# A change to a kernel

A Trainium2 kernel in raw Bass. Each change is traced through the code before it is run; then its result is given, and at the end why.

## The inputs

From the reference program:

~~~python
kernel_name = 'mk_xattn_ffn_d1_seqx_r8_ae4e09'
~~~

The reference program's inputs, by name, type and shape:

~~~text
x: float32 [8, 128, 128]
ctx_1024: float32 [8, 128, 128]
L0_xattn_wq: float32 [128, 128]
L0_xattn_bq: float32 [128]
L0_xattn_wk: float32 [128, 128]
L0_xattn_bk: float32 [128]
L0_xattn_wv: float32 [128, 128]
L0_xattn_bv: float32 [128]
L0_xattn_wo: float32 [128, 128]
L0_xattn_bo: float32 [128]
L0_ffn_norm_scale: float32 [128]
L0_ffn_gate_w: float32 [32, 128]
L0_ffn_gate_b: float32 [32]
L0_ffn_w1: float32 [32, 256, 128]
L0_ffn_b1: float32 [32, 256]
L0_ffn_w2: float32 [32, 128, 128]
L0_ffn_b2: float32 [32, 128]
~~~

## The kernel

This version passes the check below. Parts that the changes do not touch are left out, as marked.

~~~python
from contextlib import ExitStack
import numpy as np
import concourse.bass as bass
from concourse import mybir
F32 = mybir.dt.float32
BF16 = mybir.dt.bfloat16
I32 = mybir.dt.int32
U32 = mybir.dt.uint32
ALU = mybir.AluOpType
ACT = mybir.ActivationFunctionType
AX = mybir.AxisListType
P = 128
B = 8
D = 128
H = 16
DK = D // H
G = 4
HP = H // 2
E = 32
# ... lines 20 to 36 stand in the diff
    p = np.arange(P)
    c[:, C_ID:C_ID + P] = np.eye(P)
    c[:, C_TRI:C_TRI + P] = p[:, None] < p[None, :]
    c[:, C_IOTA:C_IOTA + E] = np.arange(E)
    c[:, C_BASE:C_BASE + E] = TOK * np.arange(E)
# ... lines 42 to 52 stand in the diff
    def sem(name):
        return ctx.enter_context(nc.semaphore(name))
# ... lines 55 to 61 stand in the diff
        yT_all = sb("yT_all", [P, B, P])
        yc = sb("yc", [P, 2, 2, P])
# ... lines 64 to 67 left out
        sc_sb = sb("sc_sb", [P, D])
        gate_sb = sb("gate_sb", [P, E])
# ... lines 70 to 81 stand in the diff
        small_rows = sb("small_rows", [P, NB], BF16)
        tri_bf = sb("tri_bf", [P, P], BF16)
        id_bf = sb("id_bf", [P, P], BF16)
        sel = sb("sel", [P, HP, P], BF16)
# ... lines 86 to 92 stand in the diff
        ve1 = sb("ve1", [P, B])
# ... lines 94 to 96 left out
        parts = sb("parts", [P, 2, H, 8, DK], BF16)
        res = sb("res", [P, 2, H, DK])
        qk_sb = sb("qk_sb", [P, 2, 2, HP, P], BF16)
        v_ext = sb("v_ext", [P, 2, H, 32])
# ... lines 101 to 105 left out
        pT = sb("pT", [P, 2, 2, HP // 2, P])
# ... lines 107 to 123 left out
        rows = sb("rows", [P, 2, K, ROW])
# ... lines 125 to 127 left out
        top_all = sb("top_all", [P, B, K])
        ew = sb("ew", [P, B, K])
        sw = sb("sw", [P, B])
        rsw = sb("rsw", [P, B])
        w_all = sb("w_all", [P, B, K])
        hot = sb("hot", [P, K, E])
        m_bf = sb("m_bf", [P, E], BF16)
        m_sum = sb("m_sum", [P, E], BF16)
# ... lines 136 to 160 stand in the diff
        glu = sb("glu", [P, 2, 2, FF])
        lin = sb("lin", [P, 2, 2, FF])
        sg = sb("sg", [P, 2, 2, FF])
        gs = sb("gs", [P, 2, 2, FF])
        hid = sb("hid", [P, 2, 2, FF])
        hidT = sb("hidT", [P, 2, 2, P])
        y_sb = sb("y_sb", [P, U, 2, D])
        dest = sb("dest", [P, U, 2], U32)
# ... lines 169 to 175 stand in the diff
        bank = [scores[0][:, 0:512], scores[0][:, 512:1024], scores[1][:, 0:512], scores[1][:, 512:1024]]
        bank += [ctx.enter_context(nc.psum_tensor(f"bank{i}", [P, 512], F32))[:, :] for i in range(4, 8)]
# ... lines 178 to 181 left out
        cst_ld = sem("cst_ld")
        sbias_ld = sem("sbias_ld")
        wqkv_ld = sem("wqkv_ld")
        ln_ld = sem("ln_ld")
# ... lines 186 to 192 stand in the diff
        rows_zero = sem("rows_zero")
# ... lines 194 to 200 left out
        xbo_done = sem("xbo_done")
# ... lines 202 to 213 stand in the diff
        kpart_done = sem("kpart_done")
# ... lines 215 to 243 left out
        ve2_done = sem("ve2_done")
# ... lines 245 to 251 stand in the diff
        g_done = sem("g_done")
# ... lines 253 to 275 left out
        cnt_mm = sem("cnt_mm")
        plan_step = sem("plan_step")
        diag_done = sem("diag_done")
        plan_mm = sem("plan_mm")
        tab_done = sem("tab_done")
        inv_done = sem("inv_done")
        aside_done = sem("aside_done")
        xt_ld = [sem(f"xt_ld{i}") for i in range(U)]
        xtT_mm = sem("xtT_mm")
# ... lines 285 to 293 left out
        y_mm = sem("y_mm")
        ysb_done = sem("ysb_done")
        dest_done = sem("dest_done")
        code_done = sem("code_done")
# ... lines 298 to 315 left out
        def pair_steps(fn, engine):
            for i in range(U):
                fn(0, i, True, True, i >= 2, i >= 3)
            for i in range(U):
                fn(1, i, True, True, True, True)
            with engine.Fori(2, PAIRS // U - 1) as n:
                for i in range(U):
                    fn(n, i, True, True, True, True)
            for i in range(U):
                fn(PAIRS // U - 1, i, i < U - 1, True, True, True)
            for i in range(3):
                fn(PAIRS // U, i, False, False, i < 2, True)
        def from_slot(n, i, q):
            return not isinstance(n, int) or U * n + i >= q
        def table(engine, kind, row, start, count, top):
            _, vals = nc.values_load_multi_w_load_instructions(
                tab[0:1, row, bass.ds(start, count)], engines=(kind,), min_val=0, max_val=top,
                skip_runtime_bounds_check_because="the plan clamps the expert to E-1 and the row to the expert's")
            return list(vals)
# ... lines 335 to 347 left out
        def _(sp):
            sp.dma_start(sb_row[:, :], small_b).then_inc(sbias_ld, 16)
            x_rows = x.rearrange("(b p) d -> p b d", p=P)
            ctx_rows = ctxT.rearrange("i (b t) -> i b t", b=B)
            sp.dma_start(x_sb[:, 0:4, :], x_rows[:, 0:4]).then_inc(x_ld[0], 16)
            sp.dma_start(x_sb[:, 4:8, :], x_rows[:, 4:8]).then_inc(x_ld[1], 16)
            sp.dma_start(cst[:, :], consts).then_inc(cst_ld, 16)
            sp.dma_start(wkv_sb[:, :], wkvT).then_inc(wqkv_ld, 16)
            sp.dma_start(wq_sb[:, :], wqT).then_inc(wqkv_ld, 16)
            sp.dma_start(cT_all[:, 0:2, :], ctx_rows[:, 0:2]).then_inc(c_ld[0], 16)
            sp.wait_ge(ssplit, 5)
            sp.wait_ge(rows_zero, 1)
            sp.dma_start(small_rows[0:3, :], sb_part[0:1, :, :]).then_inc(sbias_out, 16)
            sp.dma_start(cT_all[:, 2:8, :], ctx_rows[:, 2:8]).then_inc(c_ld[1], 16)
# ... lines 362 to 370 stand in the diff
                sp.dma_start(yc[:, r % 2, 0, :], yT_all[:, r, :]).then_inc(yc_ld[r % 2], 16)
                sp.dma_start(yc[:, r % 2, 1, :], cT_all[:, r, :]).then_inc(yc_ld[r % 2], 16)
            def count_sent(r):
                sp.wait_ge(sent[r % 2], 16 * K * (r // 2 + 1))
# ... lines 375 to 377 left out
            for b in range(B):
                if b in (5, 6):
                    sp.wait_ge(proj_mm, b - 1)
# ... lines 381 to 413 stand in the diff
            for b in order:
                src = returned[0:K * TOK, :].rearrange("(k b p) d -> b p k d", k=K, p=P)
                sp.dma_start(fin[:, b, :, :], src[b]).then_inc(fin_ld[b], 16)
            for b in (2, 3, 4, 0, 1, 5, 6, 7):
                sp.wait_ge(acc_done[b], K)
                sp.dma_start(out[b * P:(b + 1) * P, :], acc[:, b, :]).then_inc(out_st, 16)
# ... lines 420 to 426 stand in the diff
            pool.memset(mx_part[:, :, :], 0.0).then_inc(pool_set, 1)
            pool.memset(rows[:, :, :, :], 0.0).then_inc(pool_set, 1)
# ... lines 429 to 435 stand in the diff
                pool.wait_ge(ve1_done, h + 1)
# ... lines 437 to 439 left out
            pool.wait_ge(x_ld[1], 16)
# ... lines 441 to 446 stand in the diff
                        out=routed, out_offset=bass.IndirectOffsetOnAxis(ap=pos[:, par, k:k + 1], axis=0),
                        in_=rows[:, par, k, :], in_offset=None).then_inc(sent[par], 16)
            def step(n, par, a, b, c, p):
                t = 2 * n + par
                if c:
                    pool.wait_ge(sent_rows[par], n)
                    pool.sem_inc(pool_turn, 1)
                    code = cst[:, bass.ds(C_CODE + K * (t - 2), K)]
                    pool.tensor_copy(rows[:, par, :, D], code).then_inc(code_set, 1)
                    pool.wait_ge(rank_mm, t - 1)
                    pool.tensor_tensor(m_sum[:, :], m_sum[:, :], m_bf[:, :], ALU.add).then_inc(msum_done, 1)
# ... lines 458 to 468 left out
            def pstep(n, i, xin, work, mid, end):
                if end:
                    q, buf = U * n + i, (i + 1) % U
                    pool.wait_ge(ysb_done, q - 2)
                    pool.wait_ge(dest_done, q - 2)
                    pool.sem_inc(pool_turn, 1)
                    for h in range(2):
                        pool.indirect_dma_start(
                            out=returned,
                            out_offset=bass.IndirectOffsetOnAxis(ap=dest[:, buf, h:h + 1], axis=0),
                            in_=y_sb[:, buf, h, :], in_offset=None).then_inc(back[buf], 16)
# ... lines 480 to 495 left out
        def _(act):
            act.dma_start(bo_sb[:, :], bo.to_broadcast([P, D])).then_inc(ln_ld, 16)
            act.dma_start(sc_sb[:, :], scale.to_broadcast([P, D])).then_inc(ln_ld, 16)
            act.dma_start(gb_sb[:, :], gate_b.to_broadcast([P, E])).then_inc(ln_ld, 16)
            def copy(dst, src):
                return act.activation(dst, src, ACT.Copy)
            for h in range(2):
                act.wait_ge(yT_mm, h + 1)
                copy(yT_all[:, 4 * h:4 * h + 4, :], bank[h]).then_inc(yT_done, 1)
            def project_out(r, par):
# ... lines 506 to 512 stand in the diff
                act.wait_ge(st_mm[half], t)
                act.activation(pT[:, half, :, :, :], scores[half][:, :].rearrange("p (j i s) -> p j i s", j=2, i=HP // 2),
                               ACT.Exp, scale=float(DK) ** -0.5).then_inc(exp_done[half], 1)
            def step(n, par, a, b, c, p):
                t = 2 * n + par
                if b:
                    act.wait_ge(m_turn_mm, t)
                    copy(mT_sb[:, :], m_turned).then_inc(mT_done, 1)
                if a:
                    act.wait_ge(k_mm, t + 1)
                    copy(qk_sb[:, par, 1, :, :], turned[0].rearrange("p (i s) -> p i s", i=HP)).then_inc(k_done, 1)
# ... lines 524 to 542 left out
            def pstep(n, i, xin, work, mid, end):
                q, par = U * n + i, i % 2
                if xin:
                    act.wait_ge(xtT_mm, q + 2)
                    copy(xtT[:, 1 - par, :, :], bank[5 - par][:, 0:2 * P]).then_inc(xtT_done, 1)
                if mid:
                    act.wait_ge(hidT_mm, q - 1)
                    copy(hidT[:, par, :, :], bank[6 + par][:, 0:2 * P]).then_inc(hidT_done, 1)
                if end:
                    buf = (i + 1) % U
                    act.wait_ge(y_mm, q - 2)
                    if from_slot(n, i, U + 3):
                        act.wait_ge(back[buf], 32 * (n if i == U - 1 else n - 1))
                    copy(y_sb[:, buf, :, :], bank[3 - par][:, 0:2 * D]).then_inc(ysb_done, 1)
                if work:
                    act.wait_ge(glu_done, q + 1)
                    act.activation(sg[:, par, :, :], glu[:, par, :, :], ACT.Sigmoid, scale=ALPHA).then_inc(sg_done, 1)
# ... lines 560 to 563 left out
            for b in range(ACT_ROWS):
                act.wait_ge(fin_ld[b], 16)
                for k in range(K):
                    ins = act.activation(weighed_sb[:, b, k, :], fin[:, b, k, :], ACT.Copy, scale=w_all[:, b, k:k + 1])
                ins.then_inc(weighed, 1)
        @block.tensor
        def _(pe):
# ... lines 571 to 576 left out
            for b in range(B):
                if b % 4 == 0:
                    pe.wait_ge(y_done, b + 4)
                ins = pe.transpose(bank[b // 4][:, (b % 4) * P:(b % 4 + 1) * P], y_all[:, b, :], ident)
# ... lines 581 to 592 left out
            def turn_parts(par_bank, which):
                for i in range(HP):
                    src = parts[:, which, 2 * i:2 * i + 2, :, :].rearrange("p h s d -> p (h s d)")
                    ins = pe.transpose(turned[par_bank][:, i * P:(i + 1) * P], src, id_bf[:, :])
# ... lines 597 to 599 left out
            def scores_half(half, par):
                for l in range(HP // 2):
                    for jj in range(2):
                        i = HP // 2 * half + l
                        ins = pe.matmul(scores[half][:, 512 * jj + P * l:512 * jj + P * l + P],
                                        split_head(par, 0, i, jj), split_head(par, 1, i, jj), start=True, stop=True)
                ins.then_inc(s_mm[half], 1)
            def shifted_half(half, par):
                for l in range(HP // 2):
                    for jj in range(2):
                        i = HP // 2 * half + l
                        dst = scores[half][:, 512 * jj + P * l:512 * jj + P * l + P]
                        pe.matmul(dst, sel[64 * jj:64 * jj + 64, i, :], mT_sb[64 * jj:64 * jj + 64, :],
                                  start=True, stop=False)
                        ins = pe.matmul(dst, split_head(par, 1, i, jj), split_head(par, 0, i, jj),
                                        start=False, stop=True)
                ins.then_inc(st_mm[half], 1)
            def weigh_values(half, par):
                for g in range(2 * half, 2 * half + 2):
                    for j in range(G):
                        h = G * g + j
                        ins = pe.matmul(bank[7][32 * j:32 * j + 32, g * P:(g + 1) * P], v_ext[:, par, h, :],
                                        pT[:, half, h % 2, h // 2 - HP // 2 * half, :], start=True, stop=True)
                return ins
            def step(n, par, a, b, c, p):
# ... lines 625 to 686 left out
                if b:
# ... lines 688 to 690 left out
                    for g in range(G):
                        ins = pe.transpose(bank[4][:, g * P:(g + 1) * P], oT[:, g, :], ident)
# ... lines 693 to 710 left out
            pe.wait_ge(const_set, 6)
# ... lines 712 to 781 stand in the diff
                dve.tensor_copy(dst[:, 0, :], src).then_inc(done, 1)
                dve.wait_ge(done, 1)
                dve.tensor_tensor(mid[:, 0, :], src, dst[:, 0, :], ALU.subtract).then_inc(done, 1)
                dve.wait_ge(done, 2)
                dve.tensor_copy(dst[:, 1, :], mid[:, 0, :]).then_inc(done, 1)
                dve.wait_ge(done, 3)
                dve.tensor_tensor(mid[:, 1, :], mid[:, 0, :], dst[:, 1, :], ALU.subtract).then_inc(done, 1)
                dve.wait_ge(done, 4)
                dve.tensor_copy(dst[:, 2, :], mid[:, 1, :]).then_inc(done, 1)
            dve.memset(ones_bf[:, :], 1.0).then_inc(const_set, 1)
            dve.memset(three_bf[:, :], 0.0).then_inc(three_set, 1)
# ... lines 793 to 806 left out
            for b in range(B):
                dve.wait_ge(rs1_done, b // 4 + 1)
                dve.tensor_scalar(y_all[:, b, :], x_sb[:, b, :], mv1[:, b, 0:1], rs1[:, b:b + 1],
                                  ALU.subtract, ALU.mult).then_inc(y_done, 1)
            dve.wait_ge(cst_ld, 16)
            dve.tensor_copy(id_bf[:, :], ident).then_inc(const_set, 1)
            dve.tensor_copy(tri_bf[:, :], cst[:, C_TRI:C_TRI + P]).then_inc(const_set, 1)
            dve.tensor_scalar(sel[:, :, :], cst[:, C_IOTA:C_IOTA + HP, None].to_broadcast([P, HP, P]),
                              cst[:, C_PAIR:C_PAIR + 1], None, ALU.is_equal).then_inc(const_set, 1)
            dve.memset(ones_f[:, :], 1.0).then_inc(const_set, 1)
            dve.memset(ones_e[:, :], 1.0).then_inc(const_set, 1)
# ... lines 818 to 824 stand in the diff
            def third_part(which, second, slots, done):
                dve.tensor_tensor(parts[:, which, :, slots, :], res[:, which, :, None, :].to_broadcast([P, H, 2, DK]),
                                  parts[:, which, :, second, :], ALU.subtract).then_inc(done, 1)
            def row_max(half):
                return dve.tensor_reduce(mx[:, :, HP // 2 * half:HP // 2 * (half + 1)],
                                         scores[half][:, :].rearrange("p (j i t) -> p j i t", j=2, i=HP // 2),
                                         AX.X, ALU.max).then_inc(max_done, 1)
            def step(n, par, a, b, c, p):
# ... lines 833 to 865 left out
                if c:
                    dve.bn_stats(st2[:, :], x2[:, bass.ds(t - 2, 1), :]).then_inc(st2_done, 1)
                    dve.wait_ge(st2_done, t - 1)
                if a:
                    dve.wait_ge(p2_done, 2 * t + 2)
                    third_part(0, slice(3, 5), slice(6, 8), qpart_done)
                if c:
                    dve.bn_aggr(mv2[:, :], st2[:, :]).then_inc(mv2_done, 1)
                    dve.wait_ge(mv2_done, t - 1)
                    dve.tensor_scalar(ve2[:, :], mv2[:, 1:2], 1.0 + EPS, EPS * EPS, ALU.mult, ALU.add).then_inc(ve2_done, 1)
                    dve.scalar_tensor_tensor(out=tmp[:, :], in0=x2[:, bass.ds(t - 2, 1), :], scalar=mv2[:, 0:1],
                                             in1=sc_sb[:, :], op0=ALU.subtract, op1=ALU.mult).then_inc(tmp_done, 1)
# ... lines 878 to 891 stand in the diff
                    dve.wait_ge(g_done, t - 1)
# ... lines 893 to 895 left out
                    dve.tensor_copy(top_all[:, bass.ds(t - 2, 1), :], top[:, 0:K]).then_inc(keep_done, 1)
                    dve.max_index(topi[:, :], top[:, :], g_sb[:, :]).then_inc(topi_done, 1)
                    dve.wait_ge(topi_done, t - 1)
                    dve.tensor_tensor(hot[:, :, :], cst[:, None, C_IOTA:C_IOTA + E].to_broadcast([P, K, E]),
                                      topi[:, 0:K, None].to_broadcast([P, K, E]), ALU.is_equal).then_inc(hot_done, 1)
# ... lines 901 to 924 left out
                if c:
                    dve.wait_ge(plhot_done, t - 1)
                    with nc.allow_low_precision(reason="row numbers below 2**15 are exact"):
                        dve.tensor_reduce(pos[:, par, :], pl_hot[:, :, :], AX.X, ALU.add).then_inc(pos_done, 1)
                if b:
                    dve.wait_ge(rden_done, t)
                    dve.tensor_tensor(on[:, :].rearrange("p (h d) -> p h d", h=H), o16[:, :, 0:DK],
                                      rden[:, :, :].to_broadcast([P, H, DK]), ALU.mult).then_inc(on_done, 1)
            steps(step, dve)
            dve.wait_ge(keep_done, B)
# ... lines 935 to 987 stand in the diff
                if end:
                    buf = (i + 1) % U
                    if from_slot(n, i, U + 3):
                        dve.wait_ge(back[buf], 32 * (n if i == U - 1 else n - 1))
                    dve.wait_ge(code_done, q - 2)
                    dve.sem_inc(dve_turn, 1)
# ... lines 994 to 1000 stand in the diff
                    dve.tensor_scalar(glu[:, par, :, :], hb[:, :, 0:FF], LIMIT, None, ALU.min).then_inc(glu_done, 1)
                    dve.tensor_scalar(lin[:, par, :, :], hb[:, :, FF:2 * FF], LIMIT, -LIMIT, ALU.min,
                                      ALU.max).then_inc(lin_done, 1)
                    dve.wait_ge(sg_done, q + 1)
                    dve.tensor_tensor(gs[:, par, :, :], glu[:, par, :, :], sg[:, par, :, :], ALU.mult).then_inc(gs_done, 1)
                    dve.wait_ge(gs_done, q + 1)
                    if from_slot(n, i, 2):
                        dve.wait_ge(hidT_mm, q - 1)
                    dve.scalar_tensor_tensor(out=hid[:, par, :, :], in0=lin[:, par, :, :], scalar=1.0,
                                             in1=gs[:, par, :, :], op0=ALU.add, op1=ALU.mult).then_inc(hid_done, 1)
# ... lines 1011 to 1027 left out
            dve.tensor_tensor(c3[:, :], mv3[:, :, 0], rs3[:, :], ALU.mult).then_inc(a3_done, 1)
            dve.wait_ge(a3_done, 2)
            for b in range(B):
                dve.tensor_scalar(xr[:, b, :], x2[:, b, :], a3[:, b:b + 1], c3[:, b:b + 1],
                                  ALU.mult, ALU.subtract).then_inc(xr_done, 1)
            for bs in ([2, 3], [4, 5], [6, 7]):
                weighted_sum(dve, bs)
def kernel(x, ctx_1024, L0_xattn_wq, L0_xattn_bq, L0_xattn_wk, L0_xattn_bk, L0_xattn_wv, L0_xattn_bv,
           L0_xattn_wo, L0_xattn_bo, L0_ffn_norm_scale, L0_ffn_gate_w, L0_ffn_gate_b, L0_ffn_w1, L0_ffn_b1,
           L0_ffn_w2, L0_ffn_b2):
# ... lines 1038 to 1045 stand in the diff
        "wqT": np.asarray(L0_xattn_wq).T,
        "wkvT": np.concatenate([np.asarray(L0_xattn_wk).T, np.asarray(L0_xattn_wv).T], axis=1),
        "small_b": np.concatenate([np.asarray(v) for v in (L0_xattn_bq, L0_xattn_bk, L0_xattn_bv)]).reshape(1, NB),
# ... lines 1049 to 1057 stand in the diff
    nc = bacc.Bacc("TRN2", target_bir_lowering=False, num_devices=1)
    args = {k: nc.dram_tensor(f"in_{k}", v.shape, mybir.dt.from_np(v.dtype), kind="ExternalInput").ap()
            for k, v in arrays.items()}
    out = nc.dram_tensor("out_0", (TOK, D), F32, kind="ExternalOutput").ap()
    build(nc, out=out, **args)
    r = run_bass_kernel_spmd(nc, [{f"in_{k}": v for k, v in arrays.items()}], core_ids=[0])
    return r.results[0]["out_0"].reshape(B, P, D)
~~~

## The check

Each version is built for the chip and then run in the instruction-level simulator with its race detector on. The run must end, and the outputs must be finite and agree with the reference within bounds. A version can fail by a data race, a semaphore race, a deadlock, NaN or inf, wrong values, a read of memory that it has not written, or a refusal by the build. The simulator fills memory that was never written with NaN and refuses most reads of bytes that still belong to an earlier tile.

## Change 1, to the kernel above

~~~diff
--- before.py
+++ after.py
@@ -20,17 +20,22 @@
 K = 4
 FF = 128
 TOK = B * P
-TILES = 64
+C = 64
+FIRST = E // 2
+UNITS = 64
+TILES = FIRST + UNITS // 2
 PAIRS = TILES // 2
+WB = 8
 ACT_ROWS = 2
 U = 4
 ROW = D + 4
 LIMIT = 7.0
+ROUND = 3.0 * 2.0 ** 22
 ALPHA = 1.702
 EPS = 1e-5
-C_ID, C_TRI, C_IOTA, C_BASE, C_CODE, C_P, C_DUMMY, C_STEP = 0, 128, 256, 288, 320, 352, 353, 417
-C_PAIR = C_STEP + B
-C_END = C_PAIR + 1
+C_ID, C_TRI, C_IOTA, C_BASE, C_CODE, C_P, C_DUMMY = 0, 128, 256, 288, 320, 352, 353
+C_PAIR = C_DUMMY + UNITS // 2
+C_NEXT, C_HALF, C_PART, C_END = C_PAIR + 1, C_PAIR + 2, C_PAIR + 3, C_PAIR + 4
 NB = 3 * D
 def shape_constants():
     c = np.zeros((P, C_END), np.float32)
@@ -42,11 +47,17 @@
     b, k = np.meshgrid(np.arange(B), np.arange(K), indexing="ij")
     c[:, C_CODE:C_CODE + B * K] = (k * TOK + b * P).reshape(-1)[None, :] + p[:, None]
     c[:, C_P] = p
-    c[:, C_DUMMY:C_DUMMY + TILES] = K * TOK + P * np.arange(TILES)[None, :] + p[:, None]
-    c[:, C_STEP:C_STEP + B] = P * np.arange(B)
+    c[:, C_DUMMY:C_DUMMY + UNITS // 2] = K * TOK + P * np.arange(FIRST, TILES)[None, :] + p[:, None]
+    c[:, C_NEXT] = p + 1
+    c[:, C_HALF] = p % C
+    c[:, C_PART] = np.where(p < 3 * E, p % E, -1)
     c[:, C_PAIR] = np.where(p % 64 < 24, p % 8, -1)
     return c
-def build(nc, x, ctxT, wqT, wkvT, small_b, woT, bo, scale, gateT, gate_b, w1T, w2T, b12, consts, out):
+def blank_rows():
+    r = np.zeros((C, E, ROW), np.float32)
+    r[:, :, D] = K * TOK + C * np.arange(E)[None, :] + np.arange(C)[:, None]
+    return r
+def build(nc, x, ctxT, wqT, wkvT, small_b, woT, bo, scale, gateT, gate_b, w12T, b12, blank, consts, out):
     ctx = ExitStack()
     def sb(name, shape, dt=F32):
         return ctx.enter_context(nc.sbuf_tensor(name, shape, dt))
@@ -55,7 +66,6 @@
     with ctx:
         routed = nc.dram_tensor("routed", (E * TOK, ROW), F32, kind="Internal").ap()
         returned = nc.dram_tensor("returned", (K * TOK + TILES * P, D), F32, kind="Internal").ap()
-        bias_d = nc.dram_tensor("bias_parts", (3, P * 96), BF16, kind="Internal").ap()
         x_sb = sb("x_sb", [P, B, D])
         xbo = sb("xbo", [P, B, D])
         cT_all = sb("cT_all", [P, B, P])
@@ -70,12 +80,14 @@
         gb_sb = sb("gb_sb", [P, E])
         g_sb = sb("g_sb", [P, E])
         cst = sb("cst", [P, C_END])
-        w1_sb = sb("w1_sb", [P, E, 2 * FF])
-        w2_sb = sb("w2_sb", [P, E, D])
-        b_sb = sb("b_sb", [P, 96])
-        b_res = sb("b_res", [P, 2, 96])
-        b_part = sb("b_part", [P, 3, 96], BF16)
-        bias_rows = sb("bias_rows", [P, P * 96], BF16)
+        w12_sb = sb("w12_sb", [P, E, 2 * FF + D])
+        wb = sb("wb", [P, WB, 2, 2 * FF + D])
+        b_sb = sb("b_sb", [3 * E, 2 * FF + D])
+        b_res = sb("b_res", [3 * E, 2, 2 * FF + D])
+        b_part = sb("b_part", [3 * E, 3, 2 * FF + D], BF16)
+        bias_tab = sb("bias_tab", [P, 2 * FF + D], BF16)
+        oh_first = sb("oh_first", [P, E], BF16)
+        oh_unit = sb("oh_unit", [P, UNITS], BF16)
         sb_row = sb("sb_row", [1, NB])
         sb_res = sb("sb_res", [1, 2, NB])
         sb_part = sb("sb_part", [1, 3, NB], BF16)
@@ -86,7 +98,6 @@
         ones_bf = sb("ones_bf", [P, P], BF16)
         three_bf = sb("three_bf", [P, P], BF16)
         ones_f = sb("ones_f", [P, P])
-        zeros = sb("zeros", [P, ROW])
         ident = cst[:, C_ID:C_ID + P]
         st1 = sb("st1", [P, B, 6])
         mv1 = sb("mv1", [P, B, 2])
@@ -136,25 +147,26 @@
         place = sb("place", [P, E])
         pl_hot = sb("pl_hot", [P, K, E])
         pos = sb("pos", [P, 2, K], U32)
-        cnt = sb("cnt", [TILES, E])
-        over = sb("over", [TILES, E, B])
-        nt = sb("nt", [TILES, E])
-        ones_e = sb("ones_e", [TILES, E])
-        incl = sb("incl", [TILES, E])
-        excl = sb("excl", [TILES, E])
-        past = sb("past", [TILES, E])
-        plan = sb("plan", [TILES, 4])
-        ecol = sb("ecol", [TILES, 1])
-        e_hot = sb("e_hot", [TILES, E])
-        junk = sb("junk", [TILES, 2, E])
-        base_i = sb("base_i", [TILES, 1])
-        cnt_i = sb("cnt_i", [TILES, 1])
-        a_i = sb("a_i", [TILES, 1])
-        m_i = sb("m_i", [TILES, 1])
-        r0_i = sb("r0_i", [TILES, 1])
-        diag = sb("diag", [TILES, 4, TILES])
-        tab = sb("tab", [1, 2, TILES], I32)
-        inv = sb("inv", [P, 3, TILES])
+        cnt = sb("cnt", [UNITS, E])
+        share = sb("share", [UNITS, E])
+        whole = sb("whole", [UNITS, E])
+        nt = sb("nt", [UNITS, E])
+        ones_e = sb("ones_e", [UNITS, E])
+        incl = sb("incl", [UNITS, E])
+        excl = sb("excl", [UNITS, E])
+        past = sb("past", [UNITS, E])
+        plan = sb("plan", [UNITS, 4])
+        ecol = sb("ecol", [UNITS, 1])
+        e_hot = sb("e_hot", [UNITS, E])
+        junk = sb("junk", [UNITS, 2, E])
+        base_i = sb("base_i", [UNITS, 1])
+        cnt_i = sb("cnt_i", [UNITS, 1])
+        a_i = sb("a_i", [UNITS, 1])
+        m_i = sb("m_i", [UNITS, 1])
+        r0_i = sb("r0_i", [UNITS, 1])
+        diag = sb("diag", [UNITS, 4, UNITS])
+        tab = sb("tab", [1, 2, UNITS], I32)
+        inv = sb("inv", [P, 3, UNITS // 2])
         aside = sb("aside", [P, TILES])
         xt = sb("xt", [P, U, 2, ROW])
         xtT = sb("xtT", [P, 2, 2, P])
@@ -169,7 +181,7 @@
         dest_all = sb("dest_all", [P, TILES], U32)
         fin = sb("fin", [P, B, K, D])
         acc = y_all
-        weighed_sb = sb("weighed_sb", [P, ACT_ROWS, K, D])
+        weighed_sb = pT[:, 0:ACT_ROWS, 0, :, :]
         half_sum = yT_all[:, 0:2 * ACT_ROWS, :].rearrange("p (b k) d -> p b k d", b=ACT_ROWS)
         part_sum = cT_all[:, 0:ACT_ROWS, :]
         scores = [ctx.enter_context(nc.psum_tensor(f"scores{i}", [P, 1024], F32)) for i in range(2)]
@@ -186,7 +198,6 @@
         wo_ld = sem("wo_ld")
         ffw_ld = sem("ffw_ld")
         bias_ld = sem("bias_ld")
-        zero_set = sem("zero_set")
         filled = sem("filled")
         const_set = sem("const_set")
         three_set = sem("three_set")
@@ -202,12 +213,12 @@
         ssplit = sem("ssplit")
         sbias_out = sem("sbias_out")
         bsplit = sem("bsplit")
-        bias_out = sem("bias_out")
+        btab_set = sem("btab_set")
+        wb_ld = [sem(f"wb_ld{i}") for i in range(WB)]
         y_done = sem("y_done")
         yT_mm = sem("yT_mm")
         yT_done = sem("yT_done")
         proj_mm = sem("proj_mm")
-        p1_done = sem("p1_done")
         v_done = sem("v_done")
         r1_done = sem("r1_done")
         p2_done = sem("p2_done")
@@ -245,7 +256,6 @@
         rs2_done = sem("rs2_done")
         tmp_done = sem("tmp_done")
         code_set = sem("code_set")
-        t_done = sem("t_done")
         tT_mm = sem("tT_mm")
         tT_done = sem("tT_done")
         gate_mm = sem("gate_mm")
@@ -362,9 +372,7 @@
             sp.dma_start(wo_sb[:, :], woT).then_inc(wo_ld, 16)
             sp.dma_start(gate_sb[:, :], gateT).then_inc(wo_ld, 16)
             sp.dma_start(b_sb[:, :], b12).then_inc(bias_ld, 16)
-            sp.wait_ge(zero_set, 1)
-            sp.dma_start(routed.rearrange("(e r) c -> r e c", e=E)[0:P],
-                         zeros[:, None, :].to_broadcast([P, E, ROW])).then_inc(filled, 16)
+            sp.dma_start(routed.rearrange("(e r) c -> r e c", e=E)[0:C], blank).then_inc(filled, 16)
             sp.wait_ge(c_ld[1], 16)
             sp.wait_ge(yT_done, 2)
             def load_row(r):
@@ -381,33 +389,38 @@
                     load_row(b)
                     count_sent(b - 5)
                 e0, e1 = b * E // B, (b + 1) * E // B
-                sp.dma_start(w1_sb[:, e0:e1, :], w1T[:, e0:e1, :]).then_inc(ffw_ld, 16)
-                sp.dma_start(w2_sb[:, e0:e1, :], w2T[:, e0:e1, :]).then_inc(ffw_ld, 16)
-                if b == 3:
-                    sp.wait_ge(bsplit, 5)
-                    sp.dma_start(bias_d[:, 0:P * 64].rearrange("r (p c) -> p r c", p=P), b_part[:, :, 0:64]).then_inc(bias_out, 16)
-                    sp.dma_start(bias_d[:, P * 64:].rearrange("r (p c) -> p r c", p=P), b_part[:, :, 64:96]).then_inc(bias_out, 16)
-                if b == B - 1:
-                    sp.wait_ge(bias_out, 32)
-                    sp.wait_ge(rows_zero, 2)
-                    sp.dma_start(bias_rows[0:3, :], bias_d).then_inc(bias_out, 16)
+                sp.dma_start(w12_sb[:, e0:e1, :], w12T[:, e0:e1, :]).then_inc(ffw_ld, 16)
             for r in range(2, B - 2):
                 count_sent(r)
-            sp.wait_ge(tab_done, 1)
             for par in range(2):
                 sp.wait_ge(sent[par], 16 * K * (B // 2))
-            def load_pairs(n, again):
-                for i in range(U):
-                    if i % 2 == 0:
-                        r = table(sp, mybir.EngineType.SP, 1, 2 * U * n + 2 * i, 4, E * TOK - P)
-                    if again:
-                        sp.wait_ge(xtT_mm, U * n + i - U + 1)
-                        sp.wait_ge(code_done, U * n + i - U + 1)
-                    for h in range(2):
-                        sp.dma_start(xt[:, i, h, :], routed[bass.ds(r[2 * (i % 2) + h], P), :]).then_inc(xt_ld[i], 16)
-            load_pairs(0, False)
-            with sp.Fori(1, PAIRS // U) as n:
-                load_pairs(n, True)
+            def room(q):
+                if q >= U:
+                    sp.wait_ge(xtT_mm, q - U + 1)
+                    sp.wait_ge(code_done, q - U + 1)
+            def load_unit(q, h, half, row):
+                sp.dma_start(xt[C * half:C * half + C, q % U, h, :], routed[row, :]).then_inc(xt_ld[q % U], 16)
+            for q in range(FIRST // 2):
+                room(q)
+                for h in range(2):
+                    for half in range(2):
+                        e = 2 * (2 * q + h) + half
+                        load_unit(q, h, half, slice(e * TOK, e * TOK + C))
+            sp.wait_ge(tab_done, 1)
+            for q in range(FIRST // 2, PAIRS):
+                t = 2 * q - FIRST
+                if t % 4 == 0:
+                    rows_a = table(sp, mybir.EngineType.SP, 1, t, 4, E * TOK - C)
+                    rows_b = table(sp, mybir.EngineType.SP, 1, UNITS // 2 + t, 4, E * TOK - C)
+                    second = table(sp, mybir.EngineType.SP, 0, UNITS // 2 + t, 4, E - 1)
+                room(q)
+                for h in range(2):
+                    load_unit(q, h, 0, bass.ds(rows_a[t % 4 + h], C))
+                    load_unit(q, h, 1, bass.ds(rows_b[t % 4 + h], C))
+                if q >= FIRST // 2 + WB:
+                    sp.wait_ge(y_mm, q - WB + 1)
+                for h in range(2):
+                    sp.dma_start(wb[:, q % WB, h, :], w12T[:, bass.ds(second[t % 4 + h], 1), :]).then_inc(wb_ld[q % WB], 16)
             for i in range(U):
                 sp.wait_ge(back[i], 32 * (PAIRS // U))
             order = (2, 0, 3, 1, 4, 5, 6, 7)
@@ -420,7 +433,6 @@
             sp.wait_ge(out_st, 16 * B)
         @block.gpsimd
         def _(pool):
-            pool.memset(zeros[:, :], 0.0).then_inc(zero_set, 1)
             pool.memset(small_rows[:, :], 0.0).then_inc(rows_zero, 1)
             pool.memset(half_neg[:, :], -0.5).then_inc(pool_set, 1)
             pool.memset(v_ext[:, :, :, :], 0.0).then_inc(pool_set, 1)
@@ -429,7 +441,6 @@
             pool.memset(m_sum[:, :], 0.0).then_inc(msum_done, 1)
             for par in range(2):
                 pool.sem_inc(sent_rows[par], 1)
-            pool.memset(bias_rows[:, :], 0.0).then_inc(rows_zero, 1)
             pool.wait_ge(pool_set, 4)
             pool.memset(v_ext[:, :, :, DK:DK + 1], 1.0).then_inc(pool_set, 1)
             for h in range(2):
@@ -441,6 +452,26 @@
             pool.wait_ge(ln_ld, 48)
             pool.tensor_tensor(xbo[:, :, :], x_sb[:, :, :], bo_sb[:, None, :].to_broadcast([P, B, D]),
                                ALU.add).then_inc(xbo_done, 1)
+            pool.memset(bias_tab[:, :], 0.0).then_inc(btab_set, 1)
+            pool.memset(aside[:, 0:FIRST], 0.0).then_inc(btab_set, 1)
+            pool.wait_ge(cst_ld, 16)
+            pool.tensor_scalar(oh_first[:, :], cst[:, C_IOTA:C_IOTA + E], cst[:, C_PART:C_PART + 1], None,
+                               ALU.is_equal).then_inc(btab_set, 1)
+            pool.wait_ge(bias_ld, 16)
+            pool.tensor_copy(b_part[:, 0, :], b_sb[:, :]).then_inc(bsplit, 1)
+            pool.wait_ge(bsplit, 1)
+            pool.tensor_tensor(b_res[:, 0, :], b_sb[:, :], b_part[:, 0, :], ALU.subtract).then_inc(bsplit, 1)
+            pool.wait_ge(bsplit, 2)
+            pool.tensor_copy(b_part[:, 1, :], b_res[:, 0, :]).then_inc(bsplit, 1)
+            pool.wait_ge(bsplit, 3)
+            pool.tensor_tensor(b_res[:, 1, :], b_res[:, 0, :], b_part[:, 1, :], ALU.subtract).then_inc(bsplit, 1)
+            pool.wait_ge(bsplit, 4)
+            pool.tensor_copy(b_part[:, 2, :], b_res[:, 1, :]).then_inc(bsplit, 1)
+            pool.wait_ge(bsplit, 5)
+            pool.wait_ge(btab_set, 3)
+            for j in range(3):
+                pool.tensor_copy(bias_tab[E * j:E * (j + 1), :], b_part[E * j:E * (j + 1), j, :]).then_inc(btab_set, 1)
+                pool.wait_ge(btab_set, 4 + j)
             def scatter(par, ks):
                 for k in ks:
                     pool.indirect_dma_start(
@@ -506,7 +537,7 @@
                 act.wait_ge(proj_mm, r + 1)
                 kq = bank[6][:, 0:2 * D].rearrange("p (i h d) -> p i h d", i=2, h=H)
                 copy(parts[:, 1, :, 0:7:3, :], kq[:, 1, :, None, :].to_broadcast([P, H, 3, DK]))
-                copy(parts[:, 0, :, 0:3, :], kq[:, 0, :, None, :].to_broadcast([P, H, 3, DK])).then_inc(p1_done, 1)
+                copy(parts[:, 0, :, 0:3, :], kq[:, 0, :, None, :].to_broadcast([P, H, 3, DK]))
                 copy(v_ext[:, par, :, 0:DK],
                      bank[6][:, 2 * D:3 * D].rearrange("p (h d) -> p h d", h=H)).then_inc(v_done, 1)
             def exp_half(half, t):
@@ -712,70 +743,76 @@
             steps(step, pe)
             pe.wait_ge(msum_done, B + 1)
             pe.wait_ge(place_done, B)
-            pe.matmul(bank[7][0:TILES, 0:E], ones_bf[:, 0:TILES], m_sum[:, :], start=True, stop=True).then_inc(cnt_mm, 1)
-            pe.wait_ge(plan_step, 1)
+            pe.matmul(bank[7][0:UNITS, 0:E], ones_bf[:, 0:UNITS], m_sum[:, :], start=True, stop=True).then_inc(cnt_mm, 1)
+            pe.wait_ge(plan_step, 2)
             busy(9)
             pe.wait_ge(diag_done, 1)
-            pe.matmul(bank[6][:, 0:4 * TILES], ones_f[0:TILES, :], diag[:, :, :], start=True, stop=True).then_inc(plan_mm, 1)
-            def turn_rows(n, i):
-                pe.wait_ge(xt_ld[i], 32 * n + 32)
+            pe.matmul(bank[6][:, 0:4 * UNITS], ones_f[0:UNITS, :], diag[:, :, :], start=True, stop=True).then_inc(plan_mm, 1)
+            def turn_rows(q):
+                pe.wait_ge(xt_ld[q % U], 64 * (q // U + 1))
                 for h in range(2):
-                    ins = pe.transpose(bank[4 + i % 2][:, h * P:(h + 1) * P], xt[:, i, h, 0:D], ident)
+                    ins = pe.transpose(bank[4 + q % 2][:, h * P:(h + 1) * P], xt[:, q % U, h, 0:D], ident)
                 ins.then_inc(xtT_mm, 1)
+            def layer(dst, q, h, src, cols, first):
+                t = 2 * q + h
+                for half in range(2):
+                    rows = slice(C * half, C * half + C)
+                    if q < FIRST // 2:
+                        e = 2 * t + half
+                        hot_col, w = oh_first[:, e:e + 1], w12_sb[:, e, cols]
+                    else:
+                        u = t - FIRST + half * UNITS // 2
+                        hot_col = oh_unit[:, u:u + 1]
+                        w = wb[:, q % WB, h, cols] if half else w12_sb[:, bass.ds(first, 1), cols]
+                    pe.matmul(dst[rows, :], hot_col.to_broadcast([P, C]), bias_tab[:, cols], start=True, stop=False)
+                    ins = pe.matmul(dst[rows, :], src[:, rows], w, start=False, stop=True)
+                return ins
             ex = {}
-            def pstep(n, i, xin, work, mid, end):
-                q, par = U * n + i, i % 2
-                def turn_next():
-                    if from_slot(n, i, 1):
+            def pstep(q):
+                par = q % 2
+                if q < PAIRS - 1:
+                    if q >= 1:
                         pe.wait_ge(xtT_done, q)
-                    turn_rows(n if i < U - 1 else n + 1, (i + 1) % U)
-                if xin and from_slot(n, i, 1):
-                    turn_next()
-                if i % 2 == 0:
-                    if work:
-                        ex["h"] = table(pe, mybir.EngineType.PE, 0, 2 * U * n + 2 * i, 4, E - 1)
-                    if end:
-                        ex["y"] = table(pe, mybir.EngineType.PE, 0, 2 * U * n + 2 * i - 6,
-                                        2 if isinstance(n, int) and q == PAIRS + 2 else 4, E - 1)
-                elif end and not from_slot(n, i, 4):
-                    ex["y"] = [None, None] + table(pe, mybir.EngineType.PE, 0, 0, 2, E - 1)
-                if work:
+                    turn_rows(q + 1)
+                if q < PAIRS:
+                    t = 2 * q - FIRST
+                    if t >= 0 and t % 4 == 0:
+                        ex["h"] = table(pe, mybir.EngineType.PE, 0, t, 4, E - 1)
+                    if q >= FIRST // 2:
+                        pe.wait_ge(wb_ld[q % WB], 32 * ((q - FIRST // 2) // WB + 1))
                     pe.wait_ge(xtT_done, q + 1)
-                    if from_slot(n, i, 2):
+                    if q >= 2:
                         pe.wait_ge(lin_done, q - 1)
                     for h in range(2):
-                        e = ex["h"][2 * par + h]
                         dst = bank[par][:, h * 2 * FF:(h + 1) * 2 * FF]
-                        pe.matmul(dst, three_bf[:, :], bias_rows[:, bass.ds(e * (2 * FF), 2 * FF)],
-                                  start=True, stop=False)
-                        ins = pe.matmul(dst, xtT[:, par, h, :], w1_sb[:, bass.ds(e, 1), :],
-                                        start=False, stop=True)
+                        ins = layer(dst, q, h, xtT[:, par, h, :], slice(0, 2 * FF), ex["h"][t % 4 + h] if t >= 0 else None)
                     ins.then_inc(h_mm, 1)
-                if mid:
+                if 2 <= q < PAIRS + 2:
+                    if q == 2:
+                        pe.wait_ge(tab_done, 1)
+                        pe.wait_ge(inv_done, 5)
                     pe.wait_ge(hid_done, q - 1)
-                    if from_slot(n, i, 4):
+                    if q >= 4:
                         pe.wait_ge(hidT_done, q - 3)
                     for h in range(2):
                         ins = pe.transpose(bank[6 + par][:, h * P:(h + 1) * P], hid[:, par, h, :], ident)
                     ins.then_inc(hidT_mm, 1)
-                if end:
+                if q >= 3:
+                    t = 2 * (q - 3) - FIRST
+                    if t >= 0 and t % 4 == 0:
+                        ex["y"] = table(pe, mybir.EngineType.PE, 0, t, 4, E - 1)
                     pe.wait_ge(hidT_done, q - 2)
                     for h in range(2):
-                        e = ex["y"][2 * par + h]
                         dst = bank[3 - par][:, h * D:(h + 1) * D]
-                        pe.matmul(dst, three_bf[:, :], bias_rows[:, bass.ds(e * D + E * 2 * FF, D)],
-                                  start=True, stop=False)
-                        ins = pe.matmul(dst, hidT[:, 1 - par, h, :], w2_sb[:, bass.ds(e, 1), :],
-                                        start=False, stop=True)
+                        ins = layer(dst, q - 3, h, hidT[:, 1 - par, h, :], slice(2 * FF, 2 * FF + D),
+                                    ex["y"][t % 4 + h] if t >= 0 else None)
                     ins.then_inc(y_mm, 1)
-                if not from_slot(n, i, 1):
-                    turn_next()
-            pe.wait_ge(ffw_ld, 16 * 2 * B)
-            pe.wait_ge(bias_out, 48)
+            pe.wait_ge(ffw_ld, 16 * B)
+            pe.wait_ge(btab_set, 6)
             busy(14)
-            pe.wait_ge(inv_done, 1)
-            turn_rows(0, 0)
-            pair_steps(pstep, pe)
+            turn_rows(0)
+            for q in range(PAIRS + 3):
+                pstep(q)
         @block.vector
         def _(dve):
             def split3(src, mid, dst, done):
@@ -818,7 +855,6 @@
             dve.wait_ge(pool_set, 5)
             dve.wait_ge(xbo_done, 1)
             dve.wait_ge(ln_ld, 48)
-            dve.wait_ge(bias_ld, 16)
             def second_part(which, slots):
                 dve.tensor_copy(parts[:, which, :, slots, :],
                                 res[:, which, :, None, :].to_broadcast([P, H, 3, DK])).then_inc(p2_done, 1)
@@ -878,14 +914,12 @@
                 if a:
                     dve.wait_ge(q_mm, t + 1)
                     dve.tensor_copy(qk_sb[:, par, 0, :, :], turned[1].rearrange("p (i s) -> p i s", i=HP)).then_inc(q_done, 1)
-                if not b and not c:
-                    split3(b_sb[:, :], b_res, b_part, bsplit)
                 if c:
                     dve.wait_ge(tmp_done, t - 1)
                     dve.wait_ge(rs2_done, t - 1)
                     dve.wait_ge(sent_rows[par], n)
                     dve.tensor_scalar(rows[:, par, :, 0:D], tmp[:, None, :].to_broadcast([P, K, D]), rs2[:, 0:1], None,
-                                      ALU.mult).then_inc(t_done, 1)
+                                      ALU.mult)
                     dve.wait_ge(gate_mm, t - 1)
                     dve.scalar_tensor_tensor(out=g_sb[:, :], in0=g_ps, scalar=rs2[:, 0:1], in1=gb_sb[:, :],
                                              op0=ALU.mult, op1=ALU.add).then_inc(g_done, 1)
@@ -935,53 +969,61 @@
             dve.tensor_tensor(ew[:, :, :], top_all[:, :, :], top_all[:, :, 0:1].to_broadcast([P, B, K]),
                               ALU.subtract).then_inc(wsub_done, 1)
             dve.wait_ge(cnt_mm, 1)
-            dve.tensor_copy(cnt[:, :], bank[7][0:TILES, 0:E]).then_inc(plan_step, 1)
-            dve.wait_ge(plan_step, 1)
-            dve.tensor_tensor(over[:, :, :], cnt[:, :, None].to_broadcast([TILES, E, B]),
-                              cst[0:TILES, None, C_STEP:C_STEP + B].to_broadcast([TILES, E, B]),
-                              ALU.is_gt).then_inc(plan_step, 1)
+            dve.tensor_scalar(share[:, :], bank[7][0:UNITS, 0:E], 1.0 / C, 0.5 / C - 0.5 - 1.0 / C, ALU.mult,
+                              ALU.add).then_inc(plan_step, 1)
+            dve.tensor_copy(cnt[:, :], bank[7][0:UNITS, 0:E]).then_inc(plan_step, 1)
             dve.wait_ge(plan_step, 2)
-            dve.tensor_reduce(nt[:, :], over[:, :, :], AX.X, ALU.add).then_inc(plan_step, 1)
+            dve.tensor_scalar(whole[:, :], share[:, :], ROUND, None, ALU.add).then_inc(plan_step, 1)
             dve.wait_ge(plan_step, 3)
+            dve.tensor_scalar(nt[:, :], whole[:, :], -ROUND, 0.0, ALU.add, ALU.max).then_inc(plan_step, 1)
+            dve.wait_ge(plan_step, 4)
             dve.tensor_tensor_scan(incl[:, :], ones_e[:, :], nt[:, :], 0.0, ALU.mult, ALU.add).then_inc(plan_step, 1)
-            dve.wait_ge(plan_step, 4)
+            dve.wait_ge(plan_step, 5)
             dve.tensor_tensor(excl[:, :], incl[:, :], nt[:, :], ALU.subtract).then_inc(plan_step, 1)
-            dve.tensor_scalar(past[:, :], incl[:, :], cst[0:TILES, C_P:C_P + 1], None, ALU.is_le).then_inc(plan_step, 1)
-            dve.wait_ge(plan_step, 6)
+            dve.tensor_scalar(past[:, :], incl[:, :], cst[0:UNITS, C_P:C_P + 1], None, ALU.is_le).then_inc(plan_step, 1)
+            dve.wait_ge(plan_step, 7)
             dve.tensor_reduce(ecol[:, :], past[:, :], AX.X, ALU.add).then_inc(plan_step, 1)
-            dve.wait_ge(plan_step, 7)
+            dve.wait_ge(plan_step, 8)
             dve.tensor_scalar(plan[:, 0:1], ecol[:, :], float(E - 1), None, ALU.min).then_inc(plan_step, 1)
-            dve.wait_ge(plan_step, 8)
-            dve.tensor_scalar(e_hot[:, :], cst[0:TILES, C_IOTA:C_IOTA + E], plan[:, 0:1], None,
+            dve.wait_ge(plan_step, 9)
+            dve.tensor_scalar(e_hot[:, :], cst[0:UNITS, C_IOTA:C_IOTA + E], plan[:, 0:1], None,
                               ALU.is_equal).then_inc(plan_step, 1)
-            dve.wait_ge(plan_step, 9)
+            dve.wait_ge(plan_step, 10)
             dve.tensor_tensor_reduce(out=junk[:, 0, :], in0=e_hot[:, :], in1=excl[:, :], scale=1.0, scalar=0.0,
                                      op0=ALU.mult, op1=ALU.add, accum_out=base_i[:, :]).then_inc(plan_step, 1)
             dve.tensor_tensor_reduce(out=junk[:, 1, :], in0=e_hot[:, :], in1=cnt[:, :], scale=1.0, scalar=0.0,
                                      op0=ALU.mult, op1=ALU.add, accum_out=cnt_i[:, :]).then_inc(plan_step, 1)
-            dve.wait_ge(plan_step, 11)
-            dve.tensor_scalar(a_i[:, :], base_i[:, :], cst[0:TILES, C_P:C_P + 1], -float(P), ALU.subtract,
+            dve.wait_ge(plan_step, 12)
+            dve.tensor_scalar(a_i[:, :], base_i[:, :], cst[0:UNITS, C_NEXT:C_NEXT + 1], -float(C), ALU.subtract,
                               ALU.mult).then_inc(plan_step, 1)
-            dve.tensor_scalar(m_i[:, :], cnt_i[:, :], -float(P), 0.0, ALU.add, ALU.max).then_inc(plan_step, 1)
-            dve.wait_ge(plan_step, 13)
+            dve.tensor_scalar(m_i[:, :], cnt_i[:, :], -float(C), 0.0, ALU.add, ALU.max).then_inc(plan_step, 1)
+            dve.wait_ge(plan_step, 14)
             dve.tensor_tensor(r0_i[:, :], a_i[:, :], m_i[:, :], ALU.min).then_inc(plan_step, 1)
-            dve.wait_ge(plan_step, 14)
+            dve.wait_ge(plan_step, 15)
             dve.scalar_tensor_tensor(out=plan[:, 1:2], in0=plan[:, 0:1], scalar=float(TOK), in1=r0_i[:, :],
                                      op0=ALU.mult, op1=ALU.add).then_inc(plan_step, 1)
             dve.tensor_tensor(plan[:, 2:3], a_i[:, :], r0_i[:, :], ALU.subtract).then_inc(plan_step, 1)
             dve.tensor_tensor(plan[:, 3:4], cnt_i[:, :], r0_i[:, :], ALU.subtract).then_inc(plan_step, 1)
-            dve.wait_ge(plan_step, 17)
-            dve.tensor_tensor(diag[:, :, :], cst[0:TILES, None, C_ID:C_ID + TILES].to_broadcast([TILES, 4, TILES]),
-                              plan[:, :, None].to_broadcast([TILES, 4, TILES]), ALU.mult).then_inc(diag_done, 1)
+            dve.wait_ge(plan_step, 18)
+            dve.tensor_tensor(diag[:, :, :], cst[0:UNITS, None, C_ID:C_ID + UNITS].to_broadcast([UNITS, 4, UNITS]),
+                              plan[:, :, None].to_broadcast([UNITS, 4, UNITS]), ALU.mult).then_inc(diag_done, 1)
             dve.wait_ge(plan_mm, 1)
-            dve.tensor_copy(tab[:, :, :], bank[6][0:1, 0:2 * TILES].rearrange("p (a i) -> p a i", a=2)).then_inc(tab_done, 1)
-            dve.tensor_scalar(inv[:, 0, :], bank[6][:, 2 * TILES:3 * TILES], cst[:, C_P:C_P + 1], None, ALU.is_gt)
-            dve.tensor_scalar(inv[:, 1, :], bank[6][:, 3 * TILES:4 * TILES], cst[:, C_P:C_P + 1], None,
-                              ALU.is_le).then_inc(inv_done, 1)
-            dve.wait_ge(inv_done, 1)
+            dve.tensor_copy(tab[:, :, :], bank[6][0:1, 0:2 * UNITS].rearrange("p (a i) -> p a i", a=2)).then_inc(tab_done, 1)
+            dve.tensor_scalar(oh_unit[:, :], bank[6][:, 0:UNITS], cst[:, C_PART:C_PART + 1], None,
+                              ALU.is_equal).then_inc(inv_done, 1)
+            for half in range(2):
+                part, units = slice(C * half, C * half + C), half * UNITS // 2
+                low = bank[6][part, 2 * UNITS + units:2 * UNITS + units + UNITS // 2]
+                high = bank[6][part, 3 * UNITS + units:3 * UNITS + units + UNITS // 2]
+                dve.tensor_scalar(inv[part, 0, :], low, cst[part, C_HALF:C_HALF + 1], None, ALU.is_gt).then_inc(inv_done, 1)
+                dve.tensor_scalar(inv[part, 1, :], high, cst[part, C_HALF:C_HALF + 1], None,
+                                  ALU.is_le).then_inc(inv_done, 1)
+            dve.wait_ge(inv_done, 5)
             dve.tensor_tensor(inv[:, 2, :], inv[:, 0, :], inv[:, 1, :], ALU.max).then_inc(inv_done, 1)
-            dve.wait_ge(inv_done, 2)
-            dve.tensor_tensor(aside[:, :], inv[:, 2, :], cst[:, C_DUMMY:C_DUMMY + TILES], ALU.mult).then_inc(aside_done, 1)
+            dve.wait_ge(inv_done, 6)
+            dve.wait_ge(btab_set, 6)
+            dve.tensor_tensor(aside[:, FIRST:TILES], inv[:, 2, :], cst[:, C_DUMMY:C_DUMMY + UNITS // 2],
+                              ALU.mult).then_inc(aside_done, 1)
             dve.wait_ge(aside_done, 1)
             def pstep(n, i, xin, work, mid, end):
                 q, par = U * n + i, i % 2
@@ -994,7 +1036,7 @@
                     dve.tensor_copy(dest[:, buf, :], dest_all[:, bass.ds(2 * U * n + 2 * i - 6, 2)]).then_inc(dest_done, 1)
                 if work:
                     hb = bank[par][:, :].rearrange("p (i f) -> p i f", i=2)
-                    dve.wait_ge(xt_ld[i], 32 * n + 32)
+                    dve.wait_ge(xt_ld[i], 64 * n + 64)
                     dve.tensor_tensor(dest_all[:, bass.ds(2 * U * n + 2 * i, 2)], xt[:, i, :, D],
                                       aside[:, bass.ds(2 * U * n + 2 * i, 2)], ALU.max).then_inc(code_done, 1)
                     dve.wait_ge(h_mm, q + 1)
@@ -1038,8 +1080,8 @@
     import concourse.bacc as bacc
     from concourse.bass_utils import run_bass_kernel_spmd
     w1 = np.asarray(L0_ffn_w1).reshape(E, FF, 2, D)
-    b1 = np.asarray(L0_ffn_b1).reshape(E, FF, 2).transpose(0, 2, 1).reshape(P, -1)
-    b2 = np.asarray(L0_ffn_b2).reshape(P, -1)
+    b1 = np.asarray(L0_ffn_b1).reshape(E, FF, 2).transpose(0, 2, 1).reshape(E, 2 * FF)
+    b2 = np.asarray(L0_ffn_b2)
     arrays = {
         "x": np.asarray(x).reshape(TOK, D),
         "ctxT": np.asarray(ctx_1024).reshape(TOK, D).T,
@@ -1049,9 +1091,10 @@
         "woT": np.asarray(L0_xattn_wo).T, "bo": np.asarray(L0_xattn_bo).reshape(1, D),
         "scale": np.asarray(L0_ffn_norm_scale).reshape(1, D),
         "gateT": np.asarray(L0_ffn_gate_w).T, "gate_b": np.asarray(L0_ffn_gate_b).reshape(1, E),
-        "w1T": w1.transpose(3, 0, 2, 1).reshape(D, E, 2 * FF),
-        "w2T": np.asarray(L0_ffn_w2).transpose(2, 0, 1),
-        "b12": np.concatenate([b1, b2], axis=1),
+        "w12T": np.concatenate([w1.transpose(3, 0, 2, 1).reshape(D, E, 2 * FF),
+                                np.asarray(L0_ffn_w2).transpose(2, 0, 1)], axis=2),
+        "b12": np.tile(np.concatenate([b1, b2], axis=1), (3, 1)),
+        "blank": blank_rows(),
         "consts": shape_constants(),
     }
     arrays = {k: np.ascontiguousarray(v) for k, v in arrays.items()}
~~~

### Trace

1. The diff in order.
- Constants: `C=64`, `FIRST=16`, `UNITS=64`, `TILES=48`, `PAIRS=24`, `WB=8`; `cst` columns are relaid and `blank_rows` is new.
- Buffers: `w12_sb`, `wb`, a 96-row `b_sb`/`b_res`/`b_part`, `bias_tab`, `oh_first` and `oh_unit` replace `w1_sb`, `w2_sb`, `bias_rows`, `bias_d` and `zeros`. `over` becomes `share`/`whole`, and `weighed_sb` aliases `pT`.
- Semaphores: `btab_set` and `wb_ld[8]` arrive; `zero_set`, `bias_out`, `p1_done` and `t_done` go.
- SP: blank fill, 64-row loads, table loads, `wb` loads.
- Pool: bias split and table. ACT: one increment dropped.
- PE: `layer`, and `pstep` unrolled over q=0..26 on banks 0-7.
- DVE: plan arithmetic, `oh_unit`, `inv` by halves, `xt_ld` at 64 per fill.
- Host: `w12T`, tiled `b12`, `blank`.

2. Columns of `cst`: `C_DUMMY`=353..384, `C_PAIR`=385, `C_NEXT`=386, `C_HALF`=387, `C_PART`=388, `C_END`=389. Nothing overlaps. `C_STEP` was read only by the removed `over` line.

3. Space. Removed bytes per partition: `bias_rows` 24576, `weighed_sb` 4096, `zeros` 528, old bias buffers 1728, `over` 1024, `inv` 384, `cst` 148, `aside`/`dest_all` 128; 32612 in all. Added: `wb` 24576, bias buffers 1536+3072+2304, `bias_tab` 768, one-hots 192, `share`/`whole` 256; 32704. Growth is 92 bytes and the full total cannot be formed from the printed lines. The weights stay at 49152.

4. Is the blank fill legal and complete? `routed...[0:C]` is [64,32,132], as is `blank`. The code is 4096+64e+p, at most 6143, below the unit dummies that start at 4096+128*16=6144. The last dummy is 4096+47*128+127=10239, and `returned` has 10240 rows. All dummies are distinct. No memset feeds the fill now, so losing `zero_set` loses no producer. The pool's wait on `filled` is in omitted lines.

5. Does `nt` equal max(ceil(cnt/64)-1, 0)? `share` = cnt/64 - 0.5078125. For cnt=0 it is -0.508, rounding to -1, and the max gives 0. cnt=64: 0.492→0. cnt=65: 0.508→1. cnt=128: 1.492→1. cnt=129: 1.508→2. `ROUND` is 1.5*2^23, where the fp32 spacing is 1, and the sum is stored in fp32 `whole` before subtraction. The 4096 assignments never need more than 64 extra units.

6. `plan_step` by hand: share 1, cnt 2, whole 3, nt 4, incl 5, excl 6, past 7, ecol 8, plan0 9, e_hot 10, base 11, cnt_i 12, a 13, m 14, r0 15, plan columns 16-18. The waits 2,3,4,5,7,8,9,10,12,14,15,18 cover every producer. This matters because the Trainium skill, on VectorE's DRAIN, says that it does not make a same-engine read-after-write safe. PE waits for 2, so both reads of bank 7 are finished.

7. Could a unit load touch unwritten rows? `a=(p+1-base)*64`, `r0=min(a, max(cnt-64,0))`. For cnt=150 the first unit has a=64, r0=64, rows 64..127. The second has a=128, r0=86, rows 86..149, low=42, high=64: rows below index 42 go to dummies. A surplus unit uses expert 31: with cnt=10, r0=0, and rows 0..63 are real or blank. Its low is at least 64, so every row gets a dummy. With cnt≥64 the difference a-r0 is also at least 64. Covered by `blank` or scatters, which SP awaits through `sent[par], 16*K*(B//2)`.

8. `inv`: half 0 reads columns 128..159 and 192..223; half 1 reads 160..191 and 224..255, on partitions 64..127 with `C_HALF`=p%64. Increments: `oh_unit` 1, four comparisons to 5, then 6. Waits 5 and 6 match. `aside[:,0:16]` comes from the pool at `btab_set` 2, and DVE waits for 6.

9. Pool bias table. `btab_set`: memset 1, aside 2, one-hot 3, copies 4,5,6. Each `bsplit` stage is awaited. Copies start at partitions 0, 32, 64 for source and destination. `cst_ld` and `bias_ld` precede the reads. Rows 96..127 stay zero while `C_PART` is -1 there. The one-hot selects three rows whose sum is the bias.

10. Is `layer` legal? The stationary is a [128,64] zero-step bf16 view; the moving operand is bf16 of 256 or 128 columns. The second pair is fp32. Outputs are partitions 0..63 or 64..127, starts that the skill's column tiling allows. The skill's PSUM page says a first matmul clears bits over the bank in the quadrants it writes. Each bias/weight pair finishes before the next group starts in the same quadrants, so nothing partial is lost.

11. SP first part: q=0..7 with experts 4q+2h+half; PE uses 2(2q+h)+half, the same number. Four DMAs give 64 per fill. PE waits 64*(q//4+1), DVE 64n+64. `room(4)` asks `xtT_mm`≥1 and `code_done`≥1, the two readers of slot 0. `room(23)` asks 20, tile 19 in slot 3. Order holds.

12. SP second part: q=8 has t=0, tables at 0..3 and 32..35; q=22 has t=28, ending at 31 and 63, inside `tab`. Row 0 is the expert, row 1 the start. Half 1 of PE uses u=t-16+32, matching `second`. The DMA has [128,384] against [128,1,384]. Would a shape check refuse it? `small_rows[0:3,:]` from `sb_part[0:1,:,:]` already differs in the same way and builds.

13. `wb`: q=8..15 fill fresh slots. At q=16 SP waits `y_mm`≥9, which is tile 8 finished by both layers. PE waits 32 for 8..15 and 64 for 16..23. Does this hang? Tile 8's y is in PE step 11, which needs tile 12 turned; SP has issued 12..15 already. At q=23, `y_mm`≥16 needs PE step 18 and tile 19, both supplied.

14. PE now starts before `inv_done`. Does it hit bank 6 while DVE reads it? Steps 0 and 1 write banks 4,5,0,1. Step 2 waits `tab_done` 1 and `inv_done` 5 before bank 6; step 3 writes bank 7, read before `plan_step` 2. `oh_unit` first appears at q=8. The `busy` bank is in omitted lines, but `busy(14)` already ran before the old `inv_done` wait.

15. Pipeline reuse. `turn_rows(q+1)` waits `xtT_done`≥q, tile q-1 copied. ACT's overwrite of `xtT[1-par]` waits `xtT_mm`≥q+2, issued after h of q-1; the skill says matmuls complete in program order. Bank 0/1 reuse waits `lin_done`≥q-1. y banks rely on `hidT_done`≥q-2, an ACT copy behind the `y_sb` copy of step q-2 in ACT's strict FIFO. At q=26, y reads tile 23 and `ex["y"]` indexes 2,3 from the load at q=25.

16. Removed waits: no printed line waits on `p1_done` or `t_done`, and unchanged omitted lines cannot name deleted variables. ACT's unsignalled copies precede `v_done`. `rows_zero` 1 remains for `small_rows`.

17. `weighed_sb`: `pT[:,0:2,0,:,:]` is [128,2,4,128]. ACT writes it after `fin_ld`, which follows `back`, far behind the last `weigh_values`. The final counts `back` = 32*6 = 192 match six tiles per slot.

18. Weighing. No fault was found. The riskiest new access is PE's early run while bank 6 is being read, closed by `pe.wait_ge(inv_done, 5)` at q=2; next is `wb` reuse, closed by `sp.wait_ge(y_mm, q - WB + 1)`. Residual risk lies in SBUF space and in register use of the unrolled table loads. The forecast is that the version passes.

Verdict before the run: it passes the check (chance of passing: 83 in 100).

### Result

The version passed the check. It also gave the right result on a Trainium2 chip.

## Why change 1 passed

A near version failed with a data race:

~~~text
PsumBankConflict: PSUM bank conflict (core 0): PE WRITE(bank7) and the earlier DVE READ(bank7) both use PSUM bank 7, partitions 0-31, and nothing orders them: the earlier instruction is DVE instruction #274 and engine PE is only synchronized with DVE instructions through #273.
Prior Instruction I-4206 : DVE TensorCopy out=[dt.float32@cnt_set:[[32, 64], [1, 32]]] in=[dt.float32@bank7_set:[[512, 64], [1, 32]]]  update:S[plan_step]++1
[cut]
~~~

From that version to this one:

~~~diff
--- before.py
+++ after.py
@@ -745,5 +745,5 @@
             pe.wait_ge(place_done, B)
             pe.matmul(bank[7][0:UNITS, 0:E], ones_bf[:, 0:UNITS], m_sum[:, :], start=True, stop=True).then_inc(cnt_mm, 1)
-            pe.wait_ge(plan_step, 1)
+            pe.wait_ge(plan_step, 2)
             busy(9)
             pe.wait_ge(diag_done, 1)
~~~

The easiest place to break is bank 7 after the count matmul. The old plan read it once, in the `cnt` copy, so `pe.wait_ge(plan_step, 1)` covered that read. The change puts a second reader in front: `share` raises `plan_step` to 1 and the `cnt` copy raises it to 2. PE passes `pe.wait_ge(plan_step, 2)` only when both reads are finished, and then runs `busy(9)`.

The near version differs only in waiting for 1. Its message names the `cnt` copy, DVE #274, as the unordered bank 7 reader, with PE synchronized only through #273, likely the `share` instruction. The PE write is likely in `busy(9)`, since the diag matmul goes to bank 6; the body of `busy` is left out.

The deciding rule is in the message: two engines on the same bank and partitions need an order. The Trainium skill's PSUM page agrees: a TensorE write overlapping a VectorE read in one bank and quadrant raises `PSUM_COLLISION`. The near version was not run on a chip.

The later risk is bank 6. PE reaches it at q=2 behind `tab_done` 1 and `inv_done` 5, after the table copy, `oh_unit` and the four comparisons.

The trace in hindsight. The forecast was right. Step 6 decided it: it counted share 1 and cnt 2 and concluded that with PE's wait for 2 "both reads of bank 7 are finished". Step 14 used the same count for bank 7 and covered bank 6 with `tab_done` 1 and `inv_done` 5. Recounted: 32612 bytes removed against 32704 added, growth 92; `plan_step` ends at 18; `back` ends at 192. Step 14 rested on the left-out body of `busy`, and step 4 on omitted lines for the wait on `filled`. The pass settles for the build the open doubts about SBUF space, registers of the unrolled table loads and the [128,384] against [128,1,384] DMA. Step 18 ranked bank 6 and `wb` reuse as riskiest, while the near version broke at bank 7.

To carry over. When a change adds a second instruction that reads a PSUM bank before another engine writes it again, recount the semaphore and check that the writer's wait covers the last reader, not the first.
